# A change to a kernel

A Trainium2 kernel in raw Bass. Each change is traced through the code before it is run; then its result is given, and at the end why.

## The inputs

From the reference program:

~~~python
kernel_name = 'mk_perceiver_d2_seqx_r8_e46d29'
~~~

The reference program's inputs, by name, type and shape:

~~~text
x: float32 [64, 32, 128]
ctx_1024: float32 [64, 257, 128]
mask_Bx1x1xS2_fk0: float32 [64, 1, 1, 257]
mask_BxS2_bk0: bool [64, 257]
L0_xattn_Wq: float32 [128, 128]
L0_xattn_bq: float32 [128]
L0_xattn_Wk: float32 [128, 128]
L0_xattn_bk: float32 [128]
L0_xattn_Wv: float32 [128, 128]
L0_xattn_bv: float32 [128]
L0_xattn_Wo: float32 [128, 128]
L0_xattn_bo: float32 [128]
L0_attn_Wq: float32 [128, 128]
L0_attn_Wk: float32 [128, 64]
L0_attn_Wv: float32 [128, 64]
L0_attn_memory: float32 [64, 64]
L0_attn_memory_norm: float32 [64]
L0_attn_memory_weight: float32 [1]
L0_ffn_router_w: float32 [128, 8]
L0_ffn_router_b: float32 [8]
L0_ffn_w1: float32 [8, 128, 512]
L0_ffn_b1: float32 [8, 512]
L0_ffn_w2: float32 [8, 512, 128]
L0_ffn_b2: float32 [8, 128]
L1_xattn_Wq: float32 [128, 1024]
L1_xattn_Wkv: float32 [128, 2048]
L1_xattn_Wout: float32 [1024, 128]
L1_xattn_bout: float32 [128]
L1_xattn_g_media: float32 [128]
L1_xattn_b_media: float32 [128]
L1_xattn_g_latent: float32 [128]
L1_xattn_b_latent: float32 [128]
L1_attn_dw_w: float32 [128, 1, 4]
L1_attn_dw_b: float32 [128]
L1_attn_pw_w: float32 [128, 128]
L1_attn_pw_b: float32 [128]
L1_attn_ln1_g: float32 [128]
L1_attn_ln1_b: float32 [128]
L1_attn_f_w: float32 [384, 128]
L1_attn_f_b: float32 [384]
L1_attn_dp_w: float32 [128, 192]
L1_attn_ln2_g: float32 [128]
L1_attn_ln2_b: float32 [128]
L1_attn_mlp_w1: float32 [512, 128]
L1_attn_mlp_b1: float32 [512]
L1_attn_mlp_w2: float32 [128, 512]
L1_attn_mlp_b2: float32 [128]
L1_attn_ln3_g: float32 [128]
L1_attn_ln3_b: float32 [128]
L1_ffn_w_gate: float32 [512, 128]
L1_ffn_w_up: float32 [512, 128]
L1_ffn_w_down: float32 [128, 512]
~~~

## The kernel

This version passes the check below. Parts that the changes do not touch are left out, as marked.

~~~python
import concourse.bass as bass
from concourse import mybir
from contextlib import ExitStack
F32 = mybir.dt.float32
I32 = mybir.dt.int32
BF16 = mybir.dt.bfloat16
ALU = mybir.AluOpType
ACT = mybir.ActivationFunctionType
AXX = mybir.AxisListType.X
BATCH, LAT, D, CTX = 64, 32, 128, 257
TOK = BATCH * LAT
HEADS = 16
# ... lines 13 to 15 left out
EPS = 1e-5
# ... lines 17 to 20 left out
        self.bank = ctx.enter_context(nc.psum_tensor("bank", [128, 8, CHUNK], F32))
# ... lines 22 to 31 left out
    def sb(self, name, shape, dt=F32, ctx=None):
        return (ctx or self.ctx).enter_context(self.nc.sbuf_tensor(name, shape, dt))
# ... lines 34 to 54 left out
        def sb(prefix, shapes, dt=F32):
            return {n: core.sb(f"{prefix}_{n}", shape, dt) for n, shape in shapes.items()}
        square = [128, 128]
        self.a = sb("wa", {"wq": square, "wk": square, "wv": square, "wo": square, "bias": [128, 4], "bv": square})
        self.ctx_last, self.mask = core.sb("wa_ctx_last", [128, BATCH]), core.sb("wa_mask", [BATCH, CTX])
# ... lines 60 to 124 left out
def layernorm(core, name, src, dst, gamma=None, beta=None, twice=False, room=None, fetch=None):
    nc = core.nc
    mean, var = core.bank[:, 0:4, :], core.bank[:, 4:8, :]
    with ExitStack() as own:
        sq, rstd = room or [core.sb(f"{name}_{n}", [128, TOK], ctx=own) for n in ("sq", "rstd")]
        mean_ready, centred, squared, var_ready, log_ready, rstd_ready, scaled = core.norm_sems
        before = core.norms * NCH
        core.norms += 1
        spent, spent_sems = core.spent, core.spent_sems
        core.spent, core.spent_sems = ExitStack(), []
# ... lines 135 to 165 left out
        def _(act):
            nc.scalar.preload_act_table_set("natural_log_exp_and_others")
            for s in range(NCH + 1):
# ... lines 169 to 171 left out
                if s >= 1:
                    act.wait_ge(var_ready, before + s)
                    nc.scalar.activation(chunk(rstd, s - 1), var[:, s - 1, :], ACT.Ln, bias=(core.eps_twice if twice else core.eps)[:, 0:1],
                                         scale=1.0 + EPS if twice else 1.0).then_inc(log_ready, 1)
                    act.wait_ge(log_ready, before + s)
                    nc.scalar.activation(chunk(rstd, s - 1), chunk(rstd, s - 1), ACT.Exp, scale=-0.5).then_inc(rstd_ready, 1)
def cross_attention_0(core, t):
    nc = core.nc
    DH, GROUPS, RING = D // HEADS, 4, 4
    QUADS = BATCH // RING
    layernorm(core, "ln0", core.xT, core.yT)
    with ExitStack() as own:
        sb = lambda n, s, dt=F32: core.sb(n, s, dt, own)
        sem = core.stage_sem
        w = core.weights
        wq, wk, wv, wo, bias, bv = (w.a[n] for n in ("wq", "wk", "wv", "wo", "bias", "bv"))
# ... lines 188 to 193 left out
        P, nmax = sb("a_p", [128, 2, GROUPS, CTX]), sb("a_nmax", [128, 2, GROUPS])
        pT = sb("a_pT", [128, 2, 2, GROUPS, 4, LAT])
# ... lines 196 to 207 left out
        t_made, t_copied, o_made, o_kept = (sem(f"a_{n}") for n in ("t_made", "t_copied", "o_made", "o_kept"))
        inverted, scaled, turned, out_made = (sem(f"a_{n}") for n in ("inverted", "scaled", "turned", "out_made"))
        with nc.Block() as block:
# ... lines 211 to 223 left out
            def _(pe):
# ... lines 225 to 228 left out
                nc.tensor.matmul(core.bank[0:BATCH, 4, 0:128], w.ctx_last[:], wv[:], start=True, stop=True).then_inc(vl_made, 1)
            @block.vector
            def _(dve):
# ... lines 232 to 237 left out
                nc.vector.tensor_tensor(vl[:], core.bank[0:BATCH, 4, 0:128], bv[0:BATCH, :], ALU.add).then_inc(vl_copied, 1)
        with nc.Block() as block:
            @block.sync
            def _(sp):
# ... lines 242 to 257 left out
                for h in range(4):
                    sp.dma_start(vlast[32 * h:32 * h + 32].rearrange("p b g d -> p (b g d)"),
                                 w.vl_dram[h:h + 1].rearrange("h b e -> h (b e)").broadcast_to([32, BATCH * 32])).then_inc(vl_loaded, 16)
# ... lines 261 to 298 left out
            def _(pe):
# ... lines 300 to 330 left out
                def output(i, r, last=False):
# ... lines 332 to 341 left out
                    ins.then_inc(o_made, 1)
# ... lines 343 to 360 left out
            def _(act):
                def exponential(i, r, g):
                    n = i * RING + r
                    act.wait_ge(masked, n * GROUPS + (g + 1))
                    nc.scalar.activation(P[:, r % 2, g, :], P[:, r % 2, g, :], ACT.Exp, bias=nmax[:, r % 2, g:g + 1], scale=-1.0).then_inc(exp_made, 1)
                def transposed(i, r, k, first):
                    n = i * RING + r
                    act.wait_ge(t_made, n * 2 + (k + 1))
                    if not (first and r < 2):
                        act.wait_ge(o_made, n - 1)
                    nc.scalar.activation(pT[:, r % 2, k].rearrange("p g h q -> p (g h q)"), TP[k], ACT.Copy).then_inc(t_copied, 1)
# ... lines 372 to 386 left out
            def _(dve):
                def mask(i, r, first=False):
                    n = i * RING + r
                    dve.wait_ge(low_loaded[r % RING], (i + r // RING) * 16 + 16)
                    if not first:
                        dve.wait_ge(t_made, (n - 1) * 2)
                        dve.wait_ge(edge_made, n - 1)
                    for g in range(GROUPS):
                        dve.wait_ge(s_made, n * GROUPS + (g + 1))
                        nc.vector.nop(nofuse=True)
                        nc.vector.tensor_tensor_reduce(P[:, r % 2, g, :], S[g], low[:, r % RING, :], -1.0, 3.4e38, ALU.add, ALU.min,
                                                       accum_out=nmax[:, r % 2, g:g + 1]).then_inc(masked, 1)
                def keys(i, r, first=False):
# ... lines 400 to 403 left out
                    nc.vector.tensor_scalar(kT[:, r % 2, :], KP, bias[:, 1:2], None, ALU.add).then_inc(k_copied, 1)
                def values(i, r, first=False):
                    n = i * RING + r
                    dve.wait_ge(v_made, n + 1)
                    if not first:
                        dve.wait_ge(o_made, n - 1)
                    nc.vector.tensor_tensor(v[:, r % 2, :, :, :, 0:DH].rearrange("p k h g d -> p k (h g) d"), VP.rearrange("p (k h d) -> p k h d", k=2, d=DH),
                                            bv[:].rearrange("p (h d) -> p h d", d=DH).unsqueeze(1).broadcast_to([128, 2, HEADS, DH]), ALU.add).then_inc(v_copied, 1)
                def add_edge(i, r, last=False):
# ... lines 413 to 416 left out
                    dve.wait_ge(o_made, n + 1)
# ... lines 418 to 444 left out
        with nc.Block() as block:
            @block.vector
            def _(dve):
                for c in range(NCH):
                    nc.vector.transpose(chunk(oT, c), chunk(orow[:].rearrange("p b g d -> p (b g d)"), c)).then_inc(turned, 1)
# ... lines 450 to 454 left out
            def _(pe):
                for c in range(NCH):
                    pe.wait_ge(turned, c + 1)
                    nc.tensor.matmul(core.bank[:, c, :], wo[:], chunk(oT, c), start=True, stop=True).then_inc(out_made, 1)
def memory_attention_0(core, t):
    nc = core.nc
    DH, KV = 8, 64
    GROUPS = BATCH // 4
    layernorm(core, "ln1", core.xT, core.yT)
    with ExitStack() as own:
        sb = lambda n, s, dt=F32: core.sb(n, s, dt, own)
# ... lines 466 to 475 left out
        with nc.Block() as block:
# ... lines 477 to 525 left out
            def _(act):
                act.wait_ge(w_loaded, 128)
                act.wait_ge(gate_step, 2)
                nc.scalar.activation(gate[:, 1:2], gate[:, 0:1], ACT.Exp, scale=-1.0).then_inc(gate_step, 1)
        with ExitStack() as loop:
# ... lines 531 to 536 left out
            pT = sb("b_pT", [128, 2, 4, 128])
# ... lines 538 to 543 left out
            t_made, t_copied, o_made, o_masked, o_copied = (sem(f"b_{n}") for n in ("t_made", "t_copied", "o_made", "o_masked", "o_copied"))
# ... lines 545 to 548 left out
            clipped, relu_made, expd, elu_made, num_made, num_kept, inverted, turned, turned_kept, spread, weighed, chain = (
                sem(f"b_{n}") for n in ("clipped", "relu_made", "expd", "elu_made", "num_made", "num_kept", "inverted", "turned", "turned_kept", "spread", "weighed", "chain"))
# ... lines 551 to 571 left out
            def _(pe):
# ... lines 573 to 589 left out
                def output(i, j, first=False):
# ... lines 591 to 597 left out
                    ins.then_inc(o_made, 1)
# ... lines 599 to 607 left out
                def retrieve(n):
# ... lines 609 to 619 left out
                    if c is not None:
                        pe.wait_ge(inverted, c + 1)
                        nc.tensor.transpose(TURNED, inverse[:], core.ident[:]).then_inc(turned, 1)
# ... lines 623 to 653 left out
            def _(act):
                def transposed(i, j):
                    act.wait_ge(t_made, i * 2 + j + 1)
                    nc.scalar.activation(pT[:, j % 2], TP, ACT.Copy).then_inc(t_copied, 1)
                def masked(i, j, first=False):
                    act.wait_ge(o_made, i * 2 + j + 1)
                    if not first:
                        act.wait_ge(o_copied, i * 2 + j - 1)
# ... lines 662 to 673 left out
                def tokens(i, j, first=False):
# ... lines 675 to 677 left out
                    nc.scalar.activation(yg[:, j % 2], feats.unsqueeze(2).broadcast_to([128, 4, 4, LAT]), ACT.Copy).then_inc(yg_made, 1)
                def retrieve(n):
# ... lines 680 to 685 left out
                    if c is not None:
                        act.wait_ge(num_made, c + 1)
                        act.wait_ge(elu_made, c + 1)
                        nc.scalar.activation(chunk(low, c), NUM, ACT.Copy).then_inc(num_kept, 1)
                    c = due(n, 4)
                    if c is not None:
                        act.wait_ge(turned, c + 1)
                        if c:
                            act.wait_ge(spread, c)
                        nc.scalar.activation(inverse_t[:], TURNED, ACT.Copy).then_inc(turned_kept, 1)
# ... lines 696 to 714 left out
            def _(dve):
# ... lines 716 to 722 left out
                def normalise(i, j):
# ... lines 724 to 730 left out
                    nc.vector.tensor_tensor(probs, probs, rtotal[:, jj].unsqueeze(2).broadcast_to([128, 16, LAT]), ALU.mult).then_inc(normed, 1)
                def output(i, j):
                    n = i * 2 + j
                    dve.wait_ge(o_masked, n + 1)
                    nc.vector.tensor_reduce(aT[:, bass.ds(n * 128, 128)].rearrange("p (b q) -> p b q", b=4),
                                            odiag[:, j % 2].rearrange("p b h q -> p b q h"), AXX, ALU.add).then_inc(o_copied, 1)
                def retrieve(n):
# ... lines 738 to 746 left out
                    if c is not None:
                        dve.wait_ge(num_made, c + 1)
                        if c:
                            dve.wait_ge(turned, c)
# ... lines 751 to 758 left out
                def attended(c):
                    dve.wait_ge(o_copied, 4 * c + 4)
# ... lines 761 to 781 left out
class Context:
    RING = 6
    def __init__(self, core, own):
        sb = lambda n, s, dt=F32: core.sb(n, s, dt, own)
        self.keyT = sb("x_keyT", [128, BATCH, CTX + LAT])
        self.affine = sb("x_affine", [128, 5])
# ... lines 788 to 797 left out
    def wait_rows(self, sp):
        for n in range(self.RING):
            sp.wait_ge(self.rows_stored[n], len(range(n, BATCH // 2, self.RING)) * 16)
def experts_0(core, t, cx):
    nc = core.nc
    E, HID, KCH, CHOICES = 8, 512, 4, 2
# ... lines 804 to 806 left out
    UNITS, RING, EDGE = BATCH // 2, cx.RING, cx.RING
    LAST = UNITS
    DEEP = 4
    HEAD = 64
    BIG, BELOW_HALF = 1.5 * 2.0 ** 23, -255.0 / 512
    with ExitStack() as own:
        sb = lambda n, s, dt=F32: core.sb(n, s, dt, own)
# ... lines 814 to 846 left out
        whole, parts128, ones, before = (scratch(128) for _ in range(4))
# ... lines 848 to 863 left out
        def load_unit(sp, u):
            if u == LAST:
                sp.dma_start(ct[0:BATCH, EDGE, 0, :], t["ctx_last"]).then_inc(ct_loaded[EDGE], 16)
# ... lines 867 to 869 left out
        def fetch(sp):
            for dst, name in ((wqT, "L1_xattn_WqT"), (wkT, "L1_xattn_WkT"), (wvT, "L1_xattn_WvT"), (wout, "L1_xattn_Wout")):
                sp.dma_start(dst.rearrange("p n d -> p (n d)"), t[name]).then_inc(prod_loaded, 16)
            sp.dma_start(cx.affine[:], t["L1_xattn_affine"]).then_inc(affine_loaded, 16)
# ... lines 874 to 890 left out
        measured, summed, logged, rooted, centred, turned, kept = (
            sem(f"c_{n}") for n in ("measured", "summed", "logged", "rooted", "centred", "turned", "kept"))
# ... lines 893 to 900 left out
        def _(sp):
# ... lines 902 to 910 left out
            for u in range(UNITS):
                store_unit(u)
                if u >= 1 and u - 1 + RING < UNITS:
                    sp.wait_ge(turned, u)
# ... lines 915 to 967 left out
        def _(pe):
            def products(n, pair):
                a, b = pair
                for h in range(HEADS):
                    rows = slice(HEAD * (h % 2), HEAD * (h % 2) + HEAD)
                    at = 2 * (h % 2) + h // 8
                    ins = nc.tensor.matmul(core.bank[:, at, 128 * (h // 2 % 4):128 * (h // 2 % 4) + 128], a[rows, h // 2, :], b[rows, h // 2, :],
# ... lines 975 to 989 left out
            def down(s, at):
# ... lines 991 to 993 left out
                for k in range(KCH):
                    ins = nc.tensor.matmul(Y[s % 2][:, 0:128], hs[:, s % 2, k, :], w[:, bass.ds(at + (W2_AT + 128 * k), 128)],
                                           start=(k == 0), stop=(k == KCH - 1))
                ins.then_inc(down_made, 1)
            def turn(u):
# ... lines 999 to 1004 left out
                ins.then_inc(turned, 1)
# ... lines 1006 to 1036 left out
            at = {}
            turn_x(0)
            for s in range(SLOTS + 1):
                if s % 4 == 0 and s < SLOTS:
                    _, values = nc.values_load_multi_w_load_instructions(weight_at[0:1, s:s + 4], engines=(mybir.EngineType.PE,), min_val=0, max_val=(E - 1) * WIDTH)
                    at.update(zip(range(s, s + 4), values))
# ... lines 1043 to 1048 left out
                if s >= 1:
                    down(s - 1, at[s - 1])
            pe.wait_ge(y_kept, SLOTS)
            pe.wait_ge(last_cols_made, 1)
            for n in range(4):
                nc.tensor.matmul(core.bank[0:BATCH, n, :], cx.last_cols[:], cx.wvo[:, 4 * n:4 * n + 4, :].rearrange("p h d -> p (h d)"),
# ... lines 1055 to 1066 left out
        def _(act):
            def keep_product(n):
                dst, scale = ((cx.wqk, HEAD ** -0.5), (cx.wvo, 1.0))[n]
                act.wait_ge(product_made, n + 1)
                for odd in range(2):
                    out = dst[:].rearrange("p (m two) d -> p two m d", two=2)[:, odd]
                    src = core.bank[:, 2 * odd:2 * odd + 2, :].rearrange("p b (m d) -> p (b m) d", d=128)
                    nc.scalar.activation(out, src, ACT.Copy, scale=scale).then_inc(product_kept, 1)
            def relu(s):
# ... lines 1076 to 1078 left out
                for k in range(KCH):
                    nc.scalar.activation(hs[:, s % 2, k, :], UP[s % 2][:, 128 * k:128 * k + 128], ACT.Relu,
                                         bias=w1[:, s % 3, HID + k:HID + k + 1]).then_inc(relu_made, 1)
            def copy_x(s):
# ... lines 1083 to 1085 left out
                nc.scalar.activation(xsT[:, s % 2, :], XT[s % 2][:, 0:128], ACT.Copy).then_inc(x_kept, 1)
            def root(u):
                rows, tiles = rows_of(u)
                at = slot_of(u)
                act.wait_ge(summed, u + 1)
                nc.scalar.activation(rstd[0:rows, at, 0:tiles], moments[0:rows, at, 0:tiles, 1], ACT.Ln, bias=core.eps[0:rows, 0:1]).then_inc(logged, 1)
                act.wait_ge(logged, u + 1)
                nc.scalar.activation(rstd[0:rows, at, 0:tiles], rstd[0:rows, at, 0:tiles], ACT.Exp, scale=-0.5).then_inc(rooted, 1)
            def keep_keys(u):
                act.wait_ge(turned, u + 1)
                if u == LAST:
                    keys, src = cx.keyT[:, :, CTX + LAT - 1], TC[u % 2][:, 0:BATCH]
# ... lines 1098 to 1100 left out
                nc.scalar.activation(keys, src, ACT.Identity, bias=cx.affine[:, 1:2], scale=cx.affine[:, 0:1]).then_inc(kept, 1)
                if u == LAST:
                    nc.scalar.activation(cx.last_cols[:], src, ACT.Copy, scale=cx.affine[:, 0:1]).then_inc(last_cols_made, 1)
            for c in range(NCH):
                act.wait_ge(rows_turned, c + 1)
                nc.scalar.activation(y_rows[:, 4 * c:4 * c + 4, :].rearrange("p m d -> p (m d)"), core.bank[:, 4 + c, :], ACT.Copy).then_inc(rows_kept, 1)
# ... lines 1107 to 1110 left out
            nc.scalar.activation(digits[:, :, 1, :], in_tile, ACT.Copy, scale=order[:, 0:1]).then_inc(low_digits, 1)
# ... lines 1112 to 1125 left out
            for n in range(4):
                act.wait_ge(last_made, n + 1)
                nc.scalar.activation(last_rows[:, 512 * n:512 * n + 512], core.bank[0:BATCH, n, :], ACT.Copy).then_inc(last_kept, 1)
        @block.vector
        def _(dve):
# ... lines 1131 to 1137 left out
            def copy_weights(s, at):
                if s >= 3:
                    dve.wait_ge(relu_made, KCH * (s - 2))
                v.tensor_copy(w1[:, s % 3, :], w[:, bass.ds(at, HID + KCH)]).then_inc(w1_kept, 1)
            def copy_y(s, at):
# ... lines 1143 to 1145 left out
                v.tensor_tensor(ys[:, s % DEEP, :], Y[s % 2][:, 0:128], w[:, bass.ds(at + B2_AT, 128)], ALU.add).then_inc(y_kept, 1)
            def measure(u):
                rows, tiles = rows_of(u)
                at = slot_of(u)
                dve.wait_ge(ct_loaded[at], 16 if u == LAST else 16 * (u // RING) + 16)
                for m in range(tiles):
                    ins = v.bn_stats(stats[0:rows, at, m, :], ct[0:rows, at, m, :])
                ins.then_inc(measured, 1)
                dve.wait_ge(measured, u + 1)
                for m in range(tiles):
                    ins = v.bn_aggr(moments[0:rows, at, m, :], stats[0:rows, at, m, :])
                ins.then_inc(summed, 1)
            def normalise(u):
                rows, tiles = rows_of(u)
                at = slot_of(u)
                dve.wait_ge(rooted, u + 1)
                for m in range(tiles):
                    ins = v.tensor_scalar(ct[0:rows, at, m, :], ct[0:rows, at, m, :], moments[0:rows, at, m, 0:1], rstd[0:rows, at, m:m + 1],
# ... lines 1164 to 1228 left out
            at = {}
            def load_places(s):
                _, values = nc.values_load_multi_w_load_instructions(weight_at[0:1, s:s + 4], engines=(mybir.EngineType.DVE,), min_val=0, max_val=(E - 1) * WIDTH)
                at.update(zip(range(s, s + 4), values))
            load_places(0)
            copy_weights(0, at[0])
            for s in range(SLOTS + 1):
                if (s + 1) % 4 == 0 and s + 1 < SLOTS:
                    load_places(s + 1)
                if s + 1 < SLOTS:
                    copy_weights(s + 1, at[s + 1])
# ... lines 1240 to 1252 left out
                if s >= 1:
                    copy_y(s - 1, at[s - 1])
# ... lines 1255 to 1257 left out
def cross_attention_1(core, t, cx):
    nc = core.nc
    KEYS, BLOCKS = CTX + LAT, 9
    GROUPS = 4
    EIGHT = 8
    TURNS, UNITS = BATCH // EIGHT, EIGHT * GROUPS
    EDGE = KEYS - 1
    with ExitStack() as own:
        sb = lambda n, s, dt=F32: core.sb(n, s, dt, own)
        sem = core.stage_sem
        affine, keyT, wqk, wvo = cx.affine, cx.keyT, cx.wqk, cx.wvo
        layernorm(core, "ln3", core.xT, core.yT, affine[:, 2:3], affine[:, 3:4], twice=True)
        latT, lat_rows = core.yT, core.out
# ... lines 1271 to 1283 stand in the diff
        lat_turned, lat_kept, lat_stored = (sem(f"d_lat_{n}") for n in ("turned", "kept", "stored"))
        cleared, latents_placed = sem("d_cleared"), sem("d_latents_placed")
        lasts_made, last_turned = sem("d_lasts_made"), sem("d_last_turned")
        q_made, q_copied = sem("d_q_made"), sem("d_q_copied")
        s_made, max_made, exp_made, recip, normed, turned = (sem(f"d_{n}") for n in ("s_made", "max_made", "exp_made", "recip", "normed", "turned"))
        o_made, o_copied, out_made, out_added = (sem(f"d_{n}") for n in ("o_made", "o_copied", "out_made", "out_added"))
        a_made = sem("d_a_made")
        with nc.Block() as block:
            @block.sync
            def _(sp):
                def mask(i, b, first=False):
                    n = i * EIGHT + b
                    if not first:
                        sp.wait_ge(max_made, (n - 3) * GROUPS)
                    sp.dma_start(low[:, b % 4, :], cx.low_dram[bass.ds(n, 1), :].broadcast_to([128, KEYS])).then_inc(low_loaded[b % 4], 16)
                def rows(i, b, first=False):
                    n = i * EIGHT + b
                    if not first:
                        sp.wait_ge(o_made, n - 1)
                    for j in range(4):
                        sp.dma_start(xr[32 * j:32 * j + 32, b % 2].rearrange("p r d -> p (r d)"),
                                     cx.rows_dram[bass.ds(n, 1)].rearrange("b k r d -> (b k) (r d)")).then_inc(xr_loaded[b % 2], 16)
                sp.wait_ge(cx.mask_stored, 16)
                for b in range(4):
                    mask(0, b, True)
                for c in range(NCH):
                    sp.wait_ge(lat_kept, c + 1)
                    sp.dma_start(cx.rows_dram.rearrange("b k r d -> (b k) r d")[c * CHUNK:(c + 1) * CHUNK, BLOCKS - 1, :].rearrange("(m p) d -> p m d", p=128),
# ... lines 1312 to 1332 stand in the diff
                    b, g = divmod(u, GROUPS)
                    pool.wait_ge(recip, i * UNITS + (u + 1))
                    if g == GROUPS - 1:
                        last_keys(i * EIGHT + b)
                    p = P[:, b % 2, g, 0:EDGE]
                    nc.gpsimd.tensor_tensor(p, p, rtotal[:, b % 2, g:g + 1].broadcast_to([128, EDGE]), ALU.mult).then_inc(normed, 1)
                def last_keys(n):
                    group, b = divmod(n, 4)
                    if b == 0 and group >= 2:
                        pool.wait_ge(last_turned, group - 1)
                    at = 4 * (n % EIGHT)
                    nc.gpsimd.tensor_tensor(lasts[:, group % 2, b, at:at + 4].unsqueeze(2), P[:, b % 2, :, EDGE:KEYS], rtotal[:, b % 2, :].unsqueeze(2), ALU.mult).then_inc(lasts_made, 1)
                nc.gpsimd.tensor_copy(keyT[:, :, CTX - 1:EDGE], latT[:].rearrange("p (b q) -> p b q", b=BATCH)).then_inc(latents_placed, 1)
                nc.gpsimd.memset(lasts[:], 0.0).then_inc(cleared, 1)
                def combine(n):
# ... lines 1348 to 1365 stand in the diff
                    r, ahead = b % 4, b // 4 + 1
                    Q = FIRST_Q[r]
                    if i >= 0:
                        Q = FIRST_Q[0]
                        pe.wait_ge(q_copied, (i * 2 + ahead) * 4 + r)
# ... lines 1371 to 1374 left out
                def scores(i, b, g, first):
                    u = b * GROUPS + g
                    if g == 0 and b % 4 == 0:
                        pe.wait_ge(q_copied, (i * 2 + b // 4) * 4 + 4)
                    if not (first and u < 2):
# ... lines 1380 to 1400 stand in the diff
                            pe.wait_ge(out_added, i * 2 + ago)
                    for h in range(4 * r, 4 * r + 4):
                        ins = nc.tensor.matmul(OUT, wvo[:, h, :], a[:, ago % 2, 4 * (h % 4) + h // 4].rearrange("p b q -> p (b q)"), start=(h == 0), stop=False)
                    if r == 3:
                        group = i * 2 + ago
                        pe.wait_ge(cx.last_loaded, 64)
                        pe.wait_ge(last_turned, group + 1)
                        nc.tensor.matmul(OUT, last_values[:, group // 2, :], lastT[:, group % 2].rearrange("p b q -> p (b q)"), start=False, stop=True).then_inc(out_made, 1)
                def body(i, first, last):
                    for b in range(EIGHT):
                        scores(i, b, 0, first)
                        scores(i, b, 1, first)
                        if not (last and b >= 4):
# ... lines 1414 to 1423 stand in the diff
                        ins.then_inc(lat_turned, 1)
                for r in range(4):
                    queries(-1, 4 + r)
# ... lines 1427 to 1437 stand in the diff
                    r, ahead = b % 4, b // 4 + 1
                    act.wait_ge(q_made, (i * 2 + ahead) * 4 + (r + 1))
                    if r == 0 and not (isinstance(i, int) and i * 2 + ahead < 2):
                        act.wait_ge(s_made, (i * 2 + ahead - 1) * 4 * GROUPS)
                    Q = FIRST_Q[r if i < 0 else 0]
                    nc.scalar.activation(q[:, ahead % 2, :, 4 * r:4 * r + 4, :].rearrange("p b h q -> p h b q"),
                                         Q.rearrange("p (h b q) -> p h b q", h=4, b=4), ACT.Copy).then_inc(q_copied, 1)
                def exponential(i, u):
                    b, g = divmod(u, GROUPS)
                    act.wait_ge(max_made, i * UNITS + (u + 1))
# ... lines 1448 to 1472 stand in the diff
                    b, g = divmod(u, GROUPS)
                    if g == 0:
                        dve.wait_ge(low_loaded[b % 4], (i * 2 + b // 4) * 16 + 16)
                    if not (first and u < 2 * GROUPS):
                        dve.wait_ge(turned, i * UNITS + (u - 2 * GROUPS + 1))
                    dve.wait_ge(s_made, i * UNITS + (u + 1))
                    nc.vector.nop(nofuse=True)
                    nc.vector.tensor_tensor_reduce(P[:, b % 2, g, 0:KEYS], S[u % 2], low[:, b % 4, :], -1.0, 3.4e38, ALU.add, ALU.min,
                                                   accum_out=nmax[:, b % 2, g:g + 1]).then_inc(max_made, 1)
                def invert(i, u):
                    b, g = divmod(u, GROUPS)
                    dve.wait_ge(exp_made, i * UNITS + (u + 1))
                    nc.vector.reciprocal(rtotal[:, b % 2, g:g + 1], total[:, b % 2, g:g + 1]).then_inc(recip, 1)
# ... lines 1486 to 1494 stand in the diff
                        if group >= 2:
                            dve.wait_ge(out_made, group - 1)
                        nc.vector.transpose(lastT[:, group % 2].rearrange("p b q -> p (b q)"), lasts[:, group % 2].rearrange("p b c -> p (b c)")).then_inc(last_turned, 1)
                def project(i, ago):
                    n = i * 2 + ago
                    dve.wait_ge(out_made, n + 1)
                    toks = bass.ds(n * 128, 128)
                    nc.vector.scalar_tensor_tensor(core.xT[:, toks], OUT, affine[:, 4:5], core.xT[:, toks], ALU.add, ALU.add).then_inc(out_added, 1)
                def body(i, first, last):
# ... lines 1504 to 1511 stand in the diff
                            turn(i, u - 2, first)
                for c in range(NCH):
                    dve.wait_ge(lat_turned, c + 1)
# ... lines 1515 to 1520 stand in the diff
                project(TURNS, -2)
                project(TURNS, -1)
class Quantised:
    def __init__(self, core, own):
        self.w, self.wq = core.sb("f_w", [128, 3, 512], ctx=own), core.sb("f_wq", [128, 3, 512], BF16, own)
        self.wmean, self.winv = core.sb("f_wmean", [128, 3], ctx=own), core.sb("f_winv", [128, 3], ctx=own)
        self.loaded, self.wsum, self.wmean_made, self.wmean_kept = (core.sem(f"f_w{n}") for n in ("_loaded", "sum", "mean_made", "mean_kept"))
def recurrent_1(core, t, z):
# ... lines 1529 to 1533 left out
    core.spent, core.spent_sems = ExitStack(), []
    with ExitStack() as own:
        own.enter_context(spent)
        sb = lambda n, s, dt=F32: core.sb(n, s, dt, own)
# ... lines 1538 to 1564 left out
        def _(pe):
# ... lines 1566 to 1570 left out
            def pointwise(c):
                pe.wait_ge(tap, K)
                pe.wait_ge(shaped, c + 1)
                out, src = (m.rearrange("p (b t) -> p b t", t=LAT) for m in (BACK[c], chunk(hT, c)))
                nc.tensor.matmul(BACK[c], taps[:, 0, :], chunk(hT, c), start=True, stop=False)
                for k in range(1, K):
                    ins = nc.tensor.matmul(out[:, :, k:], taps[:, k, :], src[:, :, :LAT - k], start=False, stop=(k == K - 1))
# ... lines 1578 to 1581 left out
            def gates(pair):
                for part in range(2):
                    c = 2 * pair + part
                    pe.wait_ge(shaped, CONV + c + 1)
                    if pair:
                        pe.wait_ge(mixed, part + 1)
                    nc.tensor.matmul(GATE[part], fw[:, 0:128], chunk(hT, c), start=True, stop=True)
                    nc.tensor.matmul(CAND[part], fw[:, EXP:EXP + 128], chunk(hT, c), start=True, stop=True).then_inc(f_made, 1)
# ... lines 1590 to 1595 left out
            def project(c):
                pair, half = divmod(c, 2)
                rows = slice(64 * half, 64 * half + 64)
                pe.wait_ge(scanned, 3 * pair + 3)
                nc.tensor.matmul(SUM[c], dpa[:], seq[:, pair, half, :], start=True, stop=False)
                nc.tensor.matmul(SUM[c], dpb[rows, :], seq[rows, pair, 2, :], start=False, stop=True).then_inc(dp_made, 1)
# ... lines 1602 to 1642 left out
            project(0)
            project(1)
# ... lines 1645 to 1648 left out
            project(2)
            project(3)
# ... lines 1651 to 1674 left out
        def _(act):
# ... lines 1676 to 1678 left out
            def root(norm, c, out):
                act.wait_ge(var_made, norm + c + 1)
                nc.scalar.activation(chunk(rstd, c), out, ACT.Ln, bias=core.eps[:, 0:1]).then_inc(log_made, 1)
                if norm == ALONE:
                    nc.scalar.activation(chunk(both, c), out, ACT.Ln, bias=eps_twice[:, 0:1], scale=1.0 + EPS).then_inc(both_logged, 1)
                act.wait_ge(log_made, norm + c + 1)
                nc.scalar.activation(chunk(rstd, c), chunk(rstd, c), ACT.Exp, scale=-0.5).then_inc(root_made, 1)
                if norm == ALONE:
                    act.wait_ge(both_logged, c + 1)
                    nc.scalar.activation(chunk(both, c), chunk(both, c), ACT.Exp, scale=-0.5).then_inc(both_made, 1)
            def gates(pair):
                for part in range(3):
                    act.wait_ge(f_made, 3 * pair + part + 1)
                    h = part // 2
                    nc.scalar.activation(new[:, pair, part, :], GATE[part], ACT.Sigmoid, bias=fb[:, h:h + 1])
                    nc.scalar.activation(kept[:, pair, part, :], GATE[part], ACT.Sigmoid, bias=fneg[:, h:h + 1], scale=-1.0)
                    nc.scalar.activation(cand[:, pair, part, :], CAND[part], ACT.Sigmoid, bias=fb[:, 2 + h:3 + h]).then_inc(sig_made, 1)
            def gelu(c):
                if c >= 2:
                    act.wait_ge(down_made, c - 1)
                for k in range(KCH):
                    act.wait_ge(up_made, c * KCH + k + 1)
                    nc.scalar.activation(mid[:, c % 2, k, :], UP[k], ACT.Gelu, bias=cols[:, 13 + k:14 + k]).then_inc(act_made, 1)
# ... lines 1702 to 1761 left out
        def _(dve):
# ... lines 1763 to 1772 left out
            def scale(norm, dst, c):
# ... lines 1774 to 1784 left out
            def scan(pair, part):
                h = part // 2
                k_, n_, c_, s_ = (m[:, pair, part, :] for m in (kept, new, cand, seq))
                first_k, first_n = (m.rearrange("p (b t) -> p b t", t=LAT)[:, :, 0:1] for m in (k_, n_))
                dve.wait_ge(sig_made, 3 * pair + part + 1)
                v.scalar_tensor_tensor(c_, CAND[part], fhalf[:, 2 + h:3 + h], c_, ALU.add, ALU.max).then_inc(mixed, 1)
                dve.wait_ge(mixed, 3 * pair + part + 1)
# ... lines 1792 to 1865 left out
def quantised_ffn_1(core, t, z):
# ... lines 1867 to 1871 left out
    with ExitStack() as own:
        sb = lambda n, s, dt=F32: core.sb(n, s, dt, own)
# ... lines 1874 to 1941 left out
        def _(act):
            def keep_rows(c):
                act.wait_ge(x_turned, c + 1)
                nc.scalar.activation(core.out[:, 4 * c:4 * c + 4, :].rearrange("p m d -> p (m d)"), X[c], ACT.Copy).then_inc(x_kept, 1)
            def keep_quantised(c):
                act.wait_ge(q_turned, c + 1)
                nc.scalar.activation(chunk(xqT, c), Y[c], ACT.Copy).then_inc(xq_kept, 1)
            def silu(n):
# ... lines 1950 to 1952 left out
                nc.scalar.activation(gs[:, n % 2, :], G[n % 2], ACT.Silu, scale=sg[:, n:n + 1]).then_inc(silu_made, 1)
            def quantise(n):
                act.wait_ge(mult_made, n // 2 + 1)
                nc.scalar.activation(h[:, n % RING, :], h[:, n % RING, :], ACT.Identity, bias=plus_round[:, 0:1], scale=mult[:, n:n + 1]).then_inc(rounded, 1)
            def turned(n):
# ... lines 1958 to 1960 left out
                nc.scalar.activation(hT[:, n % 2].rearrange("p k q -> p (k q)"), T[n % 2], ACT.Identity, bias=minus_round[:, 0:1]).then_inc(t_copied, 1)
# ... lines 1962 to 1996 left out
        def _(dve):
# ... lines 1998 to 2020 left out
            def scale(pair):
# ... lines 2022 to 2053 left out
        core = Core(nc, ctx)
        core.weights = Weights(core)
# ... lines 2056 to 2126 left out
~~~

## The check

Each version is built for the chip and then run in the instruction-level simulator with its race detector on. The run must end, and the outputs must be finite and agree with the reference within bounds. A version can fail by a data race, a semaphore race, a deadlock, NaN or inf, wrong values, a read of memory that it has not written, or a refusal by the build. The simulator fills memory that was never written with NaN and refuses most reads of bytes that still belong to an earlier tile.

## Change 1, to the kernel above

~~~diff
--- before.py
+++ after.py
@@ -1271,13 +1271,13 @@
         low = sb("d_low", [128, 4, KEYS])
         xr = sb("d_xr", [128, 2, BLOCKS, 128])
         q = sb("d_q", [128, 2, 4, HEADS, LAT])
-        P, pT = sb("d_p", [128, 2, GROUPS, KEYS]), sb("d_pT", [128, 2, GROUPS, EDGE])
+        P, pT = sb("d_p", [128, 2, GROUPS, KEYS]), sb("d_pT", [128, 4, GROUPS, EDGE])
         lasts, lastT = sb("d_lasts", [128, 2, 4, 32]), sb("d_lastT", [128, 2, 4, 32])
         last_values = sb("d_last_values", [128, TURNS, 128])
         nmax, total, rtotal = (sb(f"d_{n}", [128, 2, GROUPS]) for n in ("nmax", "total", "rtotal"))
-        a, latent_part, context_part = sb("d_a", [128, 2, HEADS, 4, LAT]), *(sb(f"d_{n}_part", [128, 4, 128]) for n in ("latent", "context"))
+        a, (latent_part, context_part) = sb("d_a", [128, 2, HEADS, 4, LAT]), (core.out[:, n:n + 8, :].rearrange("p (e j) c -> p e j c", e=2) for n in (0, 8))
         S = [core.bank[:, n, 0:KEYS] for n in (0, 1)]
-        O, OL = ([core.bank[:, 2 + j, n:n + 128] for j in range(4)] for n in (0, 128))
+        O, OL = ([[core.bank[:, 2 + j, n + at:n + at + 128] for j in range(4)] for n in (0, 256)] for at in (0, 128))
         FIRST_Q, OUT = [core.bank[:, n, :] for n in (6, 7, 0, 1)], core.bank[:, 7, 0:128]
         low_loaded = [sem(f"d_low_loaded{n}") for n in range(4)]
         xr_loaded = [sem(f"d_xr_loaded{n}") for n in range(2)]
@@ -1312,21 +1312,22 @@
                                  lat_rows[:, 4 * c:4 * c + 4, :]).then_inc(lat_stored, 16)
                 sp.wait_ge(lat_stored, NCH * 16)
                 for b in range(EIGHT):
-                    rows(0, b, b < 2)
+                    if b >= 2:
+                        mask(0, b + 2)
+                    if b % 2 == 1:
+                        rows(0, b - 1, b < 2)
+                        rows(0, b, b < 2)
                     if b == 1:
                         sp.wait_ge(cx.last_stored, 16)
                         for j in range(4):
                             sp.dma_start(last_values[32 * j:32 * j + 32], cx.last_dram.rearrange("(i b) (g j) d -> j (b g) i d", i=TURNS, j=4)[j]).then_inc(cx.last_loaded, 16)
-                    if b >= 2:
-                        mask(0, b + 2)
-                for i in range(1, TURNS - 1):
+                for i in range(1, TURNS):
                     for b in range(EIGHT):
-                        rows(i, b)
-                        mask(i, b + 2)
-                for b in range(EIGHT):
-                    rows(TURNS - 1, b)
-                    if b < EIGHT - 2:
-                        mask(TURNS - 1, b + 2)
+                        if i * EIGHT + b + 2 < BATCH:
+                            mask(i, b + 2)
+                        if b % 2 == 1:
+                            rows(i, b - 1)
+                            rows(i, b)
             @block.gpsimd
             def _(pool):
                 def normalise(i, u):
@@ -1348,18 +1349,20 @@
                     pool.wait_ge(o_copied, 2 * n + 2)
                     if n % 4 == 0 and n >= 8:
                         pool.wait_ge(out_made, n // 4 - 1)
-                    nc.gpsimd.tensor_tensor(a[:, n // 4 % 2, :, n % 4, :], context_part[:].rearrange("p j (g q) -> p (j g) q", g=GROUPS),
-                                            latent_part[:].rearrange("p j (g q) -> p (j g) q", g=GROUPS), ALU.add).then_inc(a_made, 1)
+                    nc.gpsimd.tensor_tensor(a[:, n // 4 % 2, :, n % 4, :], context_part[:, n % 2].rearrange("p j (g q) -> p (j g) q", g=GROUPS),
+                                            latent_part[:, n % 2].rearrange("p j (g q) -> p (j g) q", g=GROUPS), ALU.add).then_inc(a_made, 1)
                 def body(i, first, last):
                     for u in range(UNITS):
                         b, g = divmod(u, GROUPS)
+                        n = i * EIGHT + b
+                        if g == 0 and b % 2 == 1 and n >= 5:
+                            combine(n - 5)
+                            combine(n - 4)
                         normalise(i, u)
-                        if g == 0 and i * EIGHT + b >= 2:
-                            combine(i * EIGHT + b - 2)
                 pool.wait_ge(cleared, 1)
                 unrolled(TURNS, body)
-                combine(BATCH - 2)
-                combine(BATCH - 1)
+                for n in range(BATCH - 4, BATCH):
+                    combine(n)
             @block.tensor
             def _(pe):
                 def queries(i, b):
@@ -1380,21 +1383,20 @@
                         pe.wait_ge(max_made, i * UNITS + (u - 1))
                     nc.tensor.matmul(S[u % 2], q[:, b // 4, b % 4, 4 * g:4 * g + 4, :].rearrange("p h q -> p (h q)"),
                                      keyT[:, bass.ds(i * EIGHT + b, 1), :].rearrange("p a k -> p (a k)"), start=True, stop=True).then_inc(s_made, 1)
-                def means(i, b, first=False):
-                    n = i * EIGHT + b
-                    pe.wait_ge(xr_loaded[b % 2], (i * (EIGHT // 2) + b // 2) * 64 + 64)
+                def means(n):
+                    pe.wait_ge(xr_loaded[n % 2], (n // 2) * 64 + 64)
                     pe.wait_ge(turned, (n + 1) * GROUPS)
-                    if not first:
+                    if n % 2 == 0 and n >= 2:
                         pe.wait_ge(o_copied, 2 * n)
                     for k in range(BLOCKS):
                         latents = k == BLOCKS - 1
                         for j in range(4):
                             rows = slice(32 * j, 32 * j + 32)
-                            ins = nc.tensor.matmul((OL if latents else O)[j], xr[rows, b % 2, k, :], pT[rows, b % 2, :, 32 * k:32 * k + 32],
+                            ins = nc.tensor.matmul((OL if latents else O)[n % 2][j], xr[rows, n % 2, k, :], pT[rows, n % 4, :, 32 * k:32 * k + 32],
                                                    start=(k == 0 or latents), stop=(k >= BLOCKS - 2))
                     ins.then_inc(o_made, 1)
                 def project(i, b):
-                    ago, r = divmod(b - 6, 4)
+                    ago, r = divmod(b - 8, 4)
                     if r == 0:
                         pe.wait_ge(a_made, (i * 2 + ago + 1) * 4)
                         if not (isinstance(i, int) and i * 2 + ago == 0):
@@ -1414,10 +1416,12 @@
                             queries(i, b)
                         scores(i, b, 2, first)
                         scores(i, b, 3, first)
-                        if not (first and b < 6):
+                        if not first:
                             project(i, b)
-                        if not (first and b == 0):
-                            means(i, b - 1, first and b == 1)
+                        n = i * EIGHT + b
+                        if b % 2 == 1 and n >= 3:
+                            means(n - 3)
+                            means(n - 2)
                 for m in range(TILES):
                     ins = nc.tensor.transpose(core.bank[:, 2 + m // 4, 128 * (m % 4):128 * (m % 4) + 128], latT[:, 128 * m:128 * m + 128], core.ident[:])
                     if m % 4 == 3:
@@ -1427,11 +1431,12 @@
                 pe.wait_ge(latents_placed, 1)
                 pe.wait_ge(lat_kept, NCH)
                 unrolled(TURNS, body)
-                project(TURNS, 0)
-                project(TURNS, 1)
-                means(TURNS, -1)
-                for r in range(4):
-                    project(TURNS, 2 + r)
+                for r in range(3):
+                    project(TURNS, r)
+                means(BATCH - 2)
+                means(BATCH - 1)
+                for r in range(3, 8):
+                    project(TURNS, r)
             @block.scalar
             def _(act):
                 def queries(i, b):
@@ -1448,25 +1453,28 @@
                     p = P[:, b % 2, g, 0:KEYS]
                     nc.scalar.activation(p, p, ACT.Exp, bias=nmax[:, b % 2, g:g + 1], scale=-1.0,
                                          accum_out=total[:, b % 2, g:g + 1]).then_inc(exp_made, 1)
-                def means(i, b):
-                    n = i * EIGHT + b
-                    act.wait_ge(o_made, n + 1)
-                    if n >= 1:
-                        act.wait_ge(a_made, n)
-                    nc.scalar.activation(latent_part[:], core.bank[:, 2:6, 128:256], ACT.Identity, bias=affine[:, 1:2]).then_inc(o_copied, 1)
-                    nc.scalar.activation(context_part[:], core.bank[:, 2:6, 0:128], ACT.Copy, scale=affine[:, 0:1]).then_inc(o_copied, 1)
+                def means(n):
+                    at, part = 256 * (n % 2), n % 2
+                    act.wait_ge(o_made, n - n % 2 + 2)
+                    if n >= 2:
+                        act.wait_ge(a_made, n - 1)
+                    nc.scalar.activation(latent_part[:, part], core.bank[:, 2:6, at + 128:at + 256], ACT.Identity, bias=affine[:, 1:2]).then_inc(o_copied, 1)
+                    nc.scalar.activation(context_part[:, part], core.bank[:, 2:6, at:at + 128], ACT.Copy, scale=affine[:, 0:1]).then_inc(o_copied, 1)
                 def body(i, first, last):
                     for b in range(EIGHT):
                         for g in range(GROUPS):
                             exponential(i, b * GROUPS + g)
                         if not (last and b >= 4):
                             queries(i, b)
-                        if not (first and b == 0):
-                            means(i, b - 1)
+                        n = i * EIGHT + b
+                        if b % 2 == 0 and n >= 4:
+                            means(n - 4)
+                            means(n - 3)
                 for r in range(4):
                     queries(-1, 4 + r)
                 unrolled(TURNS, body)
-                means(TURNS, -1)
+                for n in range(BATCH - 4, BATCH):
+                    means(n)
             @block.vector
             def _(dve):
                 def maximum(i, u, first):
@@ -1486,9 +1494,9 @@
                 def turn(i, u, first=False):
                     b, g = divmod(u, GROUPS)
                     dve.wait_ge(normed, i * UNITS + (u + 1))
-                    if g == 0 and not (first and b < 2):
-                        dve.wait_ge(o_made, i * EIGHT + (b - 1))
-                    nc.vector.transpose(pT[:, b % 2, g, :], P[:, b % 2, g, 0:EDGE]).then_inc(turned, 1)
+                    if g == 0 and not (first and b < 4):
+                        dve.wait_ge(o_made, i * EIGHT + (b - 3))
+                    nc.vector.transpose(pT[:, b % 4, g, :], P[:, b % 2, g, 0:EDGE]).then_inc(turned, 1)
                     if g == GROUPS - 1 and b % 4 == 3:
                         group = i * 2 + b // 4
                         dve.wait_ge(lasts_made, 4 * group + 4)
@@ -1504,8 +1512,8 @@
                     for u in range(UNITS):
                         b, g = divmod(u, GROUPS)
                         maximum(i, u, first)
-                        if b % 4 == 2 and g == 1 and not first:
-                            project(i, (b - 10) // 4)
+                        if b % 4 == 0 and g == 1 and i * EIGHT + b >= 12:
+                            project(i, (b - 12) // 4)
                         if not (first and u < 1):
                             invert(i, u - 1)
                         if not (first and u < 2):
@@ -1515,6 +1523,7 @@
                     nc.vector.tensor_tensor(lat_rows[:, 4 * c:4 * c + 4, :], core.bank[:, 2 + c, :].rearrange("p (m d) -> p m d", m=4),
                                             cx.media[:, 1, :].unsqueeze(1).broadcast_to([128, 4, 128]), ALU.subtract).then_inc(lat_kept, 1)
                 unrolled(TURNS, body)
+                project(TURNS, -3)
                 turn(TURNS, -2)
                 invert(TURNS, -1)
                 turn(TURNS, -1)
~~~

### Trace

1. The diff, in order.
- Allocations: `pT` goes from 2 to 4 slots. `latent_part` and `context_part` become views of `core.out`, with two parts each. `O` and `OL` become two column halves of banks 2 to 5.
- SP: order of `mask` and `rows`, with `rows` issued in pairs.
- Pool: `combine` in pairs at odd b (n-5, n-4); the tail is 60 to 63.
- PE: `means(n)` in pairs at odd n (n-3, n-2); `project` uses b-8; tail reordered.
- ACT: `means` in pairs at even n (n-4, n-3).
- DVE: the `turn` wait becomes b-3 and its slot b%4; `project` moves to b%4 == 0 from n = 12, with an extra `project(TURNS, -3)`.

2. Shapes. `lat_rows[:, 4*c:4*c+4, :]` over four chunks shows `core.out` as [128,16,128]. Slices n:n+8 for n = 0, 8 split into e=2, j=4, so each part is [128,4,128]. The ACT input `core.bank[:, 2:6, at:at+128]` is [128,4,128]. The unpacking `a, (latent_part, context_part)` takes a generator of two. `O[n%2][j]` is bank 2+j at columns 0 or 256, `OL` at 128 or 384; ACT reads `at` and `at+128` with `at = 256*(n%2)`. They match, and the highest column is 512, inside the bank. Pool touches SBUF only.

3. Does `core.out` still hold latent rows being stored when ACT first writes it? ACT `means(0)` waits `o_made` >= 2. PE `means(0)` waits `xr_loaded[0]` >= 64, and SP issues `rows` only after `sp.wait_ge(lat_stored, NCH * 16)`. The DVE writes of `lat_rows` precede `lat_kept`, which SP also waits for. The chain `lat_stored`, `xr_loaded`, `o_made` orders both.

4. Parts, write after read. ACT `means(n)`, n >= 2, waits `a_made` >= n-1, that is `combine(n-2)`, the last reader of part n%2. `combine(n)` waits `o_copied` >= 2n+2, both copies of n. For n=2: `a_made` >= 1; for n=63: >= 62. Exact.

5. PSUM banks 2 to 5. Could PE write one half while ACT reads the other half of the same bank? That would be a collision by the Trainium skill's PSUM page. PE `means(n)` for even n >= 2 waits `o_copied` >= 2n, every copy through n-1. Odd n has no such wait, but ACT waits `n - n % 2 + 2`: for n=4 and n=5 it is 6, so no read starts until both halves are complete. For n=0, `lat_kept` >= NCH precedes. The two engines alternate strictly.

6. `has_written`: the same page says a start clears bits for the whole bank over the quadrants written, not data. `O` has start at k=0, adds through k=7, then `OL` starts at k=8 when `O` is finished. The next batch's start hits the other half with nothing open. The four row tiles go to four different banks. In the tail, group 14 stays open in bank 7 from r=2 to r=3 while `means(62)` and `means(63)` write banks 2 to 5, so its bits survive.

7. `pT`: turning batch n overwrites slot n%4, last read by `means(n-4)`; the wait is `o_made` >= n-3. Batch 4: >= 1. Batch 8 (i=1, b=0): 5. Batch 63: 60. The skip covers only batches 0 to 3. With u-2 = -2 at i=1, b = -1 and b%4 = 3, the slot of batch 7; g is 2, no wait needed. PE reads `pT[.., n%4]` after `turned` >= 4(n+1).

8. `xr`: `rows(n)` waits `o_made` >= n-1, so `means(n-2)` is done. `low`: `mask(n)` waits `max_made` >= 4(n-3), batch n-4 reduced. Masks issued: 0 to 3, then 4 to 9, 10 to 17 and so on, ending at 63 by the `< BATCH` test. Each is issued once; `low_loaded[0]` is 48 for batch 8, as DVE waits.

9. Does the lag make a cycle? First trips:
- PE step 3: `means(0)`, `means(1)` need `turned` 8, reached in DVE batch 2.
- SP b=3: `mask(5)`, then rows 2, 3 on `o_made` 1, 2. Masks through 5 are out, so DVE runs batches 4 and 5.
- ACT step 4: `means(0)`, `means(1)` on `o_made` 2.
- PE step 5: `means(2)` on `o_copied` 4, `turned` 12 and 16 (DVE batch 4).
- Pool step 5: `combine(0)`, `combine(1)` on `o_copied` 4. ACT step 6 `means(2)` needs `a_made` 1.
- DVE batch 4, g=2 needs `o_made` 1, given at PE step 3.
In a middle trip, odd N: PE `means(N-3)` needs ACT step N-1, whose `a_made` comes from Pool step N-2, whose `o_copied` comes from ACT step N-3. SP releases `mask(N+3)` after PE step N, while DVE needs it in batch N+3. Every arrow goes backward.

10. Project, group G: PE r=0 at step 4G+8, r=3 at 4G+11. `a_made` 4G+4 comes at Pool step 4G+7. `out_added` >= G comes from DVE at batch 4G+8, g=1, which needs `out_made` G from PE step 4G+7; the scores it also needs precede `project` in PE step 4G+8. DVE group index: i=1, b=4 gives -2, group 0; i=2, b=0 gives -3, group 1; i=7, b=4 gives 12. Pool `combine(4G+8)` needs `out_made` G+1 at Pool step 4G+13, after PE step 4G+11. `lastT` for G waits `out_made` >= G-1, from PE step 4G+3, used in DVE batch 4G+4. No cycle.

11. Tail. PE step 63: group 13 r=3 gives `out_made` 14; `means(60)`, `means(61)` follow with `turned` 248, and DVE has 254 after its body. DVE `project(TURNS, -3)` is group 13 and gives `out_added` 14. PE `project(TURNS, 0)`: `a_made` 60 from Pool step 63 (`combine(58)`, `combine(59)`), and `out_added` 14. `means(62)` needs `o_copied` 124, from ACT 60 and 61 with `a_made` 59 and 60. `means(63)` needs `turned` 256 from `turn(TURNS, -1)`, which waits `out_made` 14 and `lasts_made` 64. Group 14 closes, DVE -2 gives `out_added` 15, group 15 needs `a_made` 64, and DVE -1 ends it. Sixteen groups on each side.

12. Space. `pT` grows by 2·4·288·4 = 9216 bytes; the two parts, 4096 bytes, go away: net 5120 bytes per partition. Visible large tensors (`keyT` 73984, `pT` 18432, `q` and `a` 16384 each, products, `xT`, `yT`, `out`, the rest of this stage) come to about 195000 bytes of about 212992. What else of `cx` and `core` is live sits in left-out lines, so the total cannot be formed.

13. Weighing. No race, count error or cycle appears. The riskiest new access is the ACT write into `core.out` over latent rows under DMA, closed by `sp.wait_ge(lat_stored, NCH * 16)` ahead of `rows`; next are the bank halves, closed by the paired `o_made` wait. The remaining doubt is space, with nothing printed to make it fail. The forecast is a pass.

Verdict before the run: it passes the check (chance of passing: 87 in 100).

### Result

The version passed the check. It also gave the right result on a Trainium2 chip.

## Why change 1 passed

A near version deadlocked:

~~~text
DeadlockException: Deadlock detected!
simulate(): machine quiescent with 44 timeline(s) still parked — deadlock:
  core 0 I-13312: parked on SemWait { wait: SyncWait { sync_type: semaphore, id: 122, ant_name: Some("d_out_added"), wait_mode: sem_ge_imm, wait_value: Some(14), wait_reg: None }, receive_overhead_ns: 29 }
  core 0 I-14332: parked on SemWait { wait: SyncWait { sync_type: semaphore, id: 125, ant_name: Some("d_o_made"), wait_mode: sem_ge_imm, wait_value: Some(64), wait_reg: None }, receive_overhead_ns: 4 }
[cut]
~~~

From that version to this one:

~~~diff
--- before.py
+++ after.py
@@ -1524,4 +1524,5 @@
                                             cx.media[:, 1, :].unsqueeze(1).broadcast_to([128, 4, 128]), ALU.subtract).then_inc(lat_kept, 1)
                 unrolled(TURNS, body)
+                project(TURNS, -3)
                 turn(TURNS, -2)
                 invert(TURNS, -1)
~~~

The drain at the end could most easily have broken. The change moves the DVE `project` two batches later (group 0 goes from batch 10 to batch 12), so one call fewer falls inside the loop: `if b % 4 == 0 and g == 1 and i * EIGHT + b >= 12` fires at batches 12, 16, ..., 60. That is 13 calls, groups 0 to 12. The old tail calls `project(TURNS, -2)` and `project(TURNS, -1)` cover groups 14 and 15, so `project(TURNS, -3)` must supply group 13.

The near version lacks only that line, so `d_out_added` stops at 13. PE's `project(TURNS, 0)` is group 16 - 2 = 14 and waits `out_added` >= 14, the value in the message. In the printed lines no other call waits for that value on `out_added`. `means(BATCH - 2)` and `means(BATCH - 1)` stand behind it, so `o_made` stays at 62. ACT's `means(62)` waits 62 - 0 + 2 = 64, the second printed wait.

With the line, DVE needs `out_made` >= 14. PE gives that at batch 63, where b = 7 yields ago -1, r = 3, group 13, and this needs nothing from the tail. `out_added` reaches 14 and PE goes on.

The rule comes from the code: sixteen groups need sixteen increments, each before the wait that counts it. The message confirms the counts.

The trace in hindsight. The forecast was right. Step 11 decided it: it gives group 13 to `project(TURNS, -3)`, derives `out_added` 14 and matches it to PE's wait for group 14. Step 10 supplies the other half, the last DVE call in the body being group 12. Step 12 rested on left-out lines: its net growth of 5120 bytes recounts, but the total was an estimate, and the successful build settles that doubt. Step 13 ranked the write into `core.out` as riskiest; no run shows a version without that ordering (not run). The simulator run and the correct chip result agree with the halves of banks 2 to 5 taking turns, which step 5 had argued from `n - n % 2 + 2`.

To carry over. When a change delays a pipelined stage on one engine, count its calls in the loop and in the drain, and compare the semaphore total before the drain with the first drain wait of the engine that depends on it.
